# A change to a kernel

A Trainium2 kernel in raw Bass. Each change is traced through the code before it is run; then its result is given, and at the end why.

## The inputs

From the reference program:

~~~python
kernel_name = 'mk_vit_tower_d1_tok_img768_r4_5db87c'
~~~

The reference program's inputs, by name, type and shape:

~~~text
x: float32 [4, 3, 112, 112]
L0_tok_w: float32 [192, 3, 8, 8]
L0_tok_b: float32 [192]
L0_attn_qkv_w: float32 [576, 192]
L0_attn_qkv_b: float32 [576]
L0_attn_out_w: float32 [192, 192]
L0_attn_out_b: float32 [192]
L0_ffn_Wr: float32 [16, 192]
L0_ffn_W1: float32 [16, 192, 768]
L0_ffn_b1: float32 [16, 768]
L0_ffn_W2: float32 [16, 768, 192]
L0_ffn_b2: float32 [16, 192]
~~~

## The kernel

This version passes the check below. Parts that the changes do not touch are left out, as marked.

~~~python
from contextlib import ExitStack
import concourse.bass as bass
from concourse import mybir
F32 = mybir.dt.float32
BF16 = mybir.dt.bfloat16
U32 = mybir.dt.uint32
I32 = mybir.dt.int32
ALU = mybir.AluOpType
ACT = mybir.ActivationFunctionType
AX = mybir.AxisListType.X
P = 128
IMG = 4
TP = 98
NQ = 2 * TP
NT = 2 * IMG
TOK = NT * TP
D = 192
KC = 96
H, HD = 12, 16
PARTS = 3
# ... lines 21 to 27 stand in the diff
NOV = 12
ROW = D + 2
RING = 8
EOG = 4
LAST = NE - 1
W2R = FC * D + FC
HALF = P // 2
PAIRS = FC // 2
W1R = PAIRS * 3 * P
XS_LOADS = ((0, 4), (4, 10), (10, 16))
GATHERED, EARLY = 3, 2
# ... lines 39 to 45 stand in the diff
AWAKE_VALUES = 3
WARM_SCALES = 2
GROUP = 4
PROBS = 2 * GROUP
MAGIC = 12582912.0
BIG = 65536.0
LARGE = 1e30
EPS = 1e-5
BANKS = (5, 6, 7)
FILL_HEAD, FILL_TAIL = 4, 0
C_ID, C_MAGIC, C_EXPERT, C_E128, C_THR, C_TRI16, C_OVC, C_I12, C_LT = 0, 128, 140, 156, 172, 178, 434, 450, 462
C_PICK = C_LT + TP
C_N = C_PICK + H
def schedule():
    order = [(kind, 0, 0) for kind in ("A1", "A2", "A3", "S1", "S2")]
    order += [(kind, 1, 0) for kind in ("A1", "A2", "A3", "S1", "S2")]
    beside = {0: ("A1", 2), 2: ("A2", 2), 4: ("A3", 2), 6: ("S1", 2), 8: ("S2", 2)}
    for s in range(H):
        order.append(("B", 0, s))
# ... lines 65 to 77 stand in the diff
            beside[9], beside[11] = [("L", late)], [("E1", late), ("V", last)]
        done = 0
        for s in range(H):
            order.append(("C", b, s))
            if b + 1 < IMG:
                order += [("B", b + 1, done + i) for i in range(counts[s])]
                done += counts[s]
            order += [(kind, c, 0) for kind, c in beside.get(s, []) if 0 <= c < IMG]
    order += [("E2", late, 0), ("D1", last, 0), ("D2", last, 0), ("Q", late, 0), ("G", late, 0), ("E3", late, 0),
              ("D3", last, 0), ("L", last, 0), ("E1", last, 0), ("E2", last, 0), ("Q", last, 0), ("G", last, 0),
              ("E3", last, 0)]
    return order
def vit_block(nc, xp, wtok, tokb, wqkv, wout, wr, w1, w2, b2, consts, out):
    order = schedule()
    piece, free_from, users = {}, {bank: 0 for bank in BANKS}, {bank: 0 for bank in BANKS}
    for at, (kind, b, _) in enumerate(order):
        if kind in ("B", "C", "L", "G", "Q", "V", "S1", "S2", "R"):
            continue
        for i in range(2 if kind in ("A2", "D1") else 1):
            bank = min(BANKS, key=lambda x: free_from[x])
            if (kind, b) == ("E3", IMG - 1):
                bank = COUNTS_BANK
            assert free_from[bank] <= at + 1
            piece[kind, b, i] = bank, users[bank], len(piece)
            users[bank] += 1
            free_from[bank] = (order.index(("S2", b, 0)) if kind == "A2" else at) + 1
    with ExitStack() as ctx:
        def sb(name, shape, dt=F32):
            return ctx.enter_context(nc.sbuf_tensor(name, shape, dt))
        def sem(name):
            return ctx.enter_context(nc.semaphore(name))
        ps = ctx.enter_context(nc.psum_tensor("ps", [P, 8, 512], F32))
        halves_out = nc.dram_tensor("halves_out", (2 * TOK + (EOG + 1) * CAP, D), F32, kind="Internal").ap()
        slots = nc.dram_tensor("slots", ((NE + NOV) * CAP, ROW), F32, kind="Internal").ap()
        parts_out = nc.dram_tensor("parts_out", (IMG, PARTS, 2 * D, NQ), BF16, kind="Internal").ap()
        con = sb("con", [P, C_N])
        x_sb = sb("x_sb", [TP, 2 * TOK])
        warm = sb("warm", [P, 2])
        xq = sb("xq", [KC, 2, TOK], BF16)
        wt_sb = sb("wt_sb", [KC, 2 * D])
        wtq = sb("wtq", [KC, 2, D], BF16)
        amax = sb("amax", [KC, 2])
# ... lines 120 to 127 left out
        minus = sb("minus", [P, P], BF16)
# ... lines 129 to 135 left out
        xn1 = sb("xn1", [TP, NT, D])
        xnT = sb("xnT", [P, 2, NQ])
        token_room = sb("token_room", [P, TOK])
        pick_room = sb("pick_room", [P, TOK + 2])
        parts = sb("parts", [P, PARTS, TILES * NQ], BF16)
        room = sb("room", [P, 3 * H * NQ])
        qst, kst = (room[:, 3 * H * NQ // 2 * i:3 * H * NQ // 2 * (i + 1)].bitcast(BF16)
# ... lines 143 to 150 stand in the diff
        oT = sb("oT", [P, 2, 3, NQ])
        rec = sb("rec", [TP, 2, H])
        otok = sb("otok", [TP, 2, D])
        oTT = sb("oTT", [P, 2, NQ])
        rows = [sb(f"rows{k}", [TP, NT, ROW]) for k in range(2)]
        base = xn1
        xn2T = sb("xn2T", [P, 2, NQ])
# ... lines 158 to 179 left out
        def view(width):
            taken[0] += width
            return room[:, taken[0] - width:taken[0]]
        xs = view(NE * ROW).rearrange("p (e c) -> p e c", e=NE)
        xsT = view(9 * CAP).rearrange("p (b k n) -> p b k n", b=3, k=3)
        extra_hT = (parts[:, :, :].rearrange("p q n -> p (q n)")[:, 0:2 * FC * CAP].bitcast(F32)
                    .rearrange("p (m n) -> p m n", m=FC))
        xe = view(GATHERED * D).rearrange("p (e d) -> p e d", e=GATHERED)
        eo = view(2 * D).rearrange("p (b d) -> p b d", b=2)
        eog = view((EOG + 1) * D).rearrange("p (b d) -> p b d", b=EOG + 1)
# ... lines 190 to 193 left out
        one_hot, last_id = pick_room[:, 0:TOK], pick_room[:, TOK:TOK + 2]
        split_in = [x_sb[:, 0:NT * D].rearrange("p (t d) -> p t d", t=NT), h]
        extra_cmp = view(NE * NE)[0:TP, :]
        extra_e = view(3 * NE)[0:TP, :].rearrange("p (i e) -> p i e", i=3)
        extra_val = view(2 * NT * NE)[0:TP, :].rearrange("p (i t e) -> p i t e", i=2, t=NT)
        extra_sel = view(2 * NT * NE)[0:TP, :].rearrange("p (k t e) -> p k t e", k=2, t=NT)
        extra_slotf = view(2 * NT)[0:TP, :].rearrange("p (k t) -> p k t", k=2)
        extra_slot = view(2 * NT)[0:TP, :].bitcast(U32).rearrange("p (k t) -> p k t", k=2)
        extra_idf = view(NOV + 1)[0:1, :]
        extra_id = view(NOV + 1)[0:1, :].bitcast(I32)
        ident = con[:, C_ID:C_ID + P]
        con_in, x_in, wt_in, small_in, row_in, pad_in = (sem(n) for n in
            ("con_in", "x_in", "wt_in", "small_in", "row_in", "pad_in"))
        ring_in = [sem(f"ring_in{i}") for i in range(RING)]
        scales_ready, clipped, weights_quantised = sem("scales_ready"), sem("clipped"), sem("weights_quantised")
        dve_link, pool_link = sem("dve_link"), sem("pool_link")
        pool_set = sem("pool_set")
        padded = sem("padded")
        amax_ready, amax_turned, scale_diag, scale_spread, quantised = (sem(n) for n in
            ("amax_ready", "amax_turned", "scale_diag", "scale_spread", "quantised"))
        tok_done, h_ready, xn1_ready = sem("tok_done"), sem("h_ready"), sem("xn1_ready")
        misc_ready = sem("misc_ready")
        bank_read = {bank: sem(f"bank_read{bank}") for bank in BANKS}
        var_ready, rstd_ready = sem("var_ready"), sem("rstd_ready")
# ... lines 218 to 224 stand in the diff
            ("xn2_ready", "lexp_ready", "mask_ready", "slot_ready", "base_ready", "rows_ready"))
        halves_zeroed, scattered = sem("halves_zeroed"), sem("scattered")
        xs_in = [sem(f"xs_in{i}") for i in range(len(XS_LOADS))]
        t_done, xsT_ready, w1_done, gelu_done, w2_done, eo_ready, eog_ready = (sem(n) for n in
            ("t_done", "xsT_ready", "w1_done", "gelu_done", "w2_done", "eo_ready", "eog_ready"))
        added = [sem(f"added{i}") for i in range(EOG)]
        numbered, ids_known, chosen = sem("numbered"), sem("ids_known"), sem("chosen")
        halves_in = [sem(f"halves_in{c}") for c in range(IMG // 2)]
        last_sum, picked, summed, both_ready, out_ready, out_done = (sem(n) for n in
            ("last_sum", "picked", "summed", "both_ready", "out_ready", "out_done"))
        acc_ready, counted, counts_read, extra_known, extra_scattered = (sem(n) for n in
            ("acc_ready", "counted", "counts_read", "extra_known", "extra_scattered"))
        numbers_set, numbers_ready, outside_ready, within_ready, at_slot_ready, early_in = (sem(n) for n in
            ("numbers_set", "numbers_ready", "outside_ready", "within_ready", "at_slot_ready", "early_in"))
        extra_seen, extras_out = sem("extra_seen"), sem("extras_out")
        second_known, second_ready, gates_ready = sem("second_known"), sem("second_ready"), sem("gates_ready")
        extra_in, extra_turned, extra_x, extra_w1, extra_gelu, extra_w2, extra_sum, extra_out, extra_added = (
            sem(n) for n in ("extra_in", "extra_turned", "extra_x", "extra_w1", "extra_gelu", "extra_w2",
                             "extra_sum", "extra_out", "extra_added"))
        def load_of(e):
            return next(i for i, (first, end) in enumerate(XS_LOADS) if first <= e < end)
        block = ctx.enter_context(nc.Block())
        def bank_of(kind, b, i=0):
            return piece[kind, b, i][0]
        def bank_is_free(pe, kind, b, i=0):
            bank, turn, _ = piece[kind, b, i]
            if turn:
                pe.wait_ge(bank_read[bank], turn)
        def prob(n):
            return probs[n // GROUP % 2][:, n % GROUP]
        def computed(eng, kind, b, i=0):
            eng.wait_ge(misc_ready, piece[kind, b, i][2] + 1)
        def read_out(eng, kind, b, i=0):
            bank, turn, _ = piece[kind, b, i]
            eng.wait_ge(bank_read[bank], turn + 1)
        def freed_by(kind, b, i=0):
            return bank_read[piece[kind, b, i][0]]
# ... lines 262 to 267 left out
        def turned_in(bank):
            return ps[:, bank:bank + 2, 0:CAP].rearrange("p h (k n) -> p k h n", k=2)
# ... lines 270 to 277 left out
        def bring_half(eng, k):
# ... lines 279 to 282 left out
            for c in range(0, IMG, 2):
                at = TOK * k + NQ * c
                eng.dma_start(split_in[k][:, 2 * c:2 * c + 4, :],
                              halves_out[at:at + 2 * NQ, :].rearrange("(t p) d -> p t d", p=TP)
                              ).then_inc(halves_in[c // 2], 16)
        def store_out(eng, c):
            eng.wait_ge(out_ready, c + 1)
            eng.dma_start(out[NQ * c:NQ * (c + 1), :].rearrange("(t p) d -> p t d", p=TP),
                          base[:, 2 * c:2 * c + 2, :]).then_inc(out_done, 16)
        @block.sync
        def _(sp):
            sp.dma_start(x_sb[0:KC, :], xp).then_inc(x_in, 16)
# ... lines 295 to 301 left out
            def load_second(e):
                r = e % RING
                sp.dma_start(ring2[:, r, :], w2[e]).then_inc(ring_in[r], 16)
                sp.dma_start(ringb[:, r, :], b2[e:e + 1, :].to_broadcast([P, D])).then_inc(ring_in[r], 16)
# ... lines 306 to 310 left out
            def load_stacks(b):
                for p in range(PARTS):
                    sp.wait_ge(part_stored[p], 16 * (b + 1))
                    for i, stack in ((0, qst), (1, kst)):
# ... lines 315 to 318 left out
            for kind, b, s in order:
                if kind == "S2":
                    store_parts(b)
                if kind == "S2" and b < 3:
                    load_stacks(b)
                if kind == "R":
                    sp.wait_ge(st_done, H * (b - 2))
                    load_stacks(b)
                if kind == "C" and s % 3 == 1:
                    sp.wait_ge(st_done, H * b + s)
# ... lines 329 to 332 left out
                if kind == "E1" and b == 0:
                    sp.dma_start(halves_out[0:2 * TOK, :].rearrange("(t p) d -> p t d", p=TP),
                                 padrow[0:TP, 0, 0:D].unsqueeze(1).to_broadcast([TP, 2 * NT, D])
                                 ).then_inc(halves_zeroed, 16)
            sp.wait_ge(st_done, H * IMG)
# ... lines 338 to 340 left out
            for i, (first, end) in enumerate(XS_LOADS):
                sp.dma_start(xs[:, first:end, :],
                             slots[first * CAP:end * CAP, :].rearrange("(e p) c -> p e c", p=CAP)
# ... lines 344 to 348 left out
            def load_extra(i):
# ... lines 350 to 354 left out
                sp.dma_start(ringb[:, 0, :], b2[bass.ds(e, 1), :].to_broadcast([P, D])).then_inc(extra_in, 16)
# ... lines 356 to 370 left out
        def image(ap, b):
            return ap.rearrange("p (k n) -> p k n", k=2)[:, :, NQ * b:NQ * (b + 1)]
        @block.gpsimd
        def _(pool):
# ... lines 375 to 377 left out
            nc.gpsimd.iota(padrow[:, :, ROW - 1:ROW].bitcast(U32), pattern=[[CAP, EOG + 1], [0, 1]], base=2 * TOK,
                           channel_multiplier=1).then_inc(pool_set, 1)
            pool.wait_ge(pool_link, 1)
            for k in range(2):
                nc.gpsimd.tensor_copy(rows[k][:, :, ROW - 1:ROW].bitcast(U32),
                                      tokid[:, k, :].unsqueeze(2)).then_inc(pool_set, 1)
            nc.gpsimd.memset(vaug[:, :, :, :, HD:32], 1.0).then_inc(pool_set, 1)
# ... lines 385 to 397 stand in the diff
                nc.gpsimd.tensor_tensor(rstd[:, some], var[:, some], power[:, some], ALU.pow).then_inc(rstd_ready, 1)
            pool_links = [2]
            def link(ins):
                pool_links[0] += 1
                ins.then_inc(pool_link, 1)
                pool.wait_ge(pool_link, pool_links[0])
# ... lines 404 to 420 left out
            for kind, b, _ in order:
                if kind == "D3":
# ... lines 423 to 450 left out
            def extra_tile(i):
                pool.wait_ge(extra_out, i + 1)
                pool.sem_inc(extra_seen, 1)
# ... lines 454 to 460 left out
            pool.sem_inc(extras_out, 1)
        def bring_group(act, group):
            act.wait_ge(pv_done, group + 1)
            b = group // 3
            if b >= 2:
                computed(act, "D1", b - 2, 1)
            nc.scalar.copy(oT[:, b % 2, group % 3, :],
                           ps[:, 4, 0:NQ]).then_inc(oT_ready, 1)
        @block.scalar
        def _(act):
            act.dma_start(con[:, :], consts).then_inc(con_in, 16)
            act.wait_ge(pool_link, 2)
            nc.scalar.activation(warm[:, 0:1], padrow[:, 0, 0:1], ACT.Exp)
            act.dma_start(rowb[:, :], tokb.to_broadcast([TP, D])).then_inc(row_in, 16)
            act.wait_ge(pool_set, 1)
            for i in range(EOG):
                act.dma_start(slots[0:NE * CAP, :].rearrange("(t i p) c -> i p t c", i=EOG, p=CAP)[i],
                              padrow[:, i, :].unsqueeze(1).to_broadcast([P, NE // EOG, ROW])).then_inc(pad_in, 16)
            act.dma_start(slots[NE * CAP:(NE + NOV) * CAP, :].rearrange("(t p) c -> p t c", p=CAP),
                          padrow[:, EOG, :].unsqueeze(1).to_broadcast([P, NOV, ROW])).then_inc(pad_in, 16)
# ... lines 481 to 487 stand in the diff
                                     bias=con[0:KC, C_MAGIC:C_MAGIC + 1]).then_inc(quantised, 1)
            def take_parts(b, p):
                for i, (at, width) in enumerate(((0, XW), (XW, YW))):
                    if p == 0:
                        computed(act, "A2", b, i)
                        if b:
# ... lines 494 to 497 left out
                    nc.scalar.copy(parts[:, p, at:at + width],
                                   ps[:, bank_of("A2", b, i), 0:width]).then_inc(part_ready, 1)
                    if p == PARTS - 1:
                        act.wait_ge(part_ready, 2 * PARTS * b + 2 * p + i + 1)
                        act.sem_inc(freed_by("A2", b, i), 1)
            for kind, b, s in order:
                if kind in ("A1", "D2", "E1"):
                    pb = ps[0:KC, bank_of(kind, b), 0:2 * NQ].rearrange("p (k n) -> p k n", k=2)
                    computed(act, kind, b)
                if kind == "A1":
                    if b:
                        computed(act, "A3", b - 1)
                    nc.scalar.copy(xnT[0:KC, :, :], pb).then_inc(freed_by(kind, b), 1)
                if kind in ("A2", "S1", "S2"):
                    take_parts(b, ("A2", "S1", "S2").index(kind))
                if kind == "A3":
                    computed(act, kind, b)
# ... lines 515 to 518 left out
                    nc.scalar.copy(vaug[:, b % 3, :, :, 0:HD],
                                   ps[0:TP, bank_of(kind, b), 0:2 * D].rearrange("p (t h d) -> p t h d", t=2, h=H)
                                   ).then_inc(freed_by(kind, b), 1)
                if kind == "C":
                    n = H * b + s
                    act.wait_ge(st_done, n + 1)
                    if n >= PROBS:
                        act.wait_ge(pv_done, n // GROUP - 1)
                    nc.scalar.activation(prob(n),
                                         ps[0:TP, 2 + n % 2, 0:2 * NQ].rearrange("p (k n) -> p k n", k=2),
# ... lines 529 to 533 left out
                if kind == "D2":
                    if b:
                        read_out(act, "D3", b - 1)
                    nc.scalar.copy(oTT[0:KC, :, :], pb).then_inc(freed_by(kind, b), 1)
                if kind == "E1":
                    if b:
                        read_out(act, "E2", b - 1)
                    nc.scalar.copy(xn2T[0:KC, :, :], pb).then_inc(freed_by(kind, b), 1)
                    nc.scalar.copy(rows[1][:, 2 * b:2 * b + 2, 0:D], rows[0][:, 2 * b:2 * b + 2, 0:D]
                                   ).then_inc(rows_ready, 1)
                if kind == "Q":
                    read_out(act, "E2", b)
# ... lines 546 to 557 left out
            def later_tile(i):
                extra_first(i)
                act.wait_ge(extra_w2, 2 * i + 2)
                nc.scalar.copy(warm[0:1, 1:2], con[0:1, 0:1])
# ... lines 562 to 579 left out
        @block.vector
        def _(dve):
            links = [0]
            def link(ins):
                links[0] += 1
                ins.then_inc(dve_link, 1)
                dve.wait_ge(dve_link, links[0])
# ... lines 587 to 592 stand in the diff
            V.tensor_reduce(amax[:, 1:2], wt_sb[:, :], AX, ALU.max,
                            apply_absolute_value=True).then_inc(amax_ready, 1)
            dve.wait_ge(x_in, 16)
            V.tensor_reduce(amax[:, 0:1], x_sb[0:KC, :], AX, ALU.max,
                            apply_absolute_value=True).then_inc(amax_ready, 1)
            dve.wait_ge(amax_turned, 1)
            link(V.tensor_reduce(qs[:, 0:1], ps[0:2, 5, 0:KC], AX, ALU.max))
            link(V.tensor_scalar(qs[:, 1:2], qs[:, 0:1], 1e-8, 1.0 / 127.0, ALU.max, ALU.mult))
            V.tensor_scalar(qs[:, 2:4], con[0:2, C_ID:C_ID + 2], qs[:, 1:2], None, ALU.mult).then_inc(scale_diag, 1)
            dve.wait_ge(scale_spread, 1)
            link(V.tensor_copy(sc[:, 0:2], ps[:, 5, 256:258]))
            link(V.tensor_tensor(sc[:, 2:3], sc[:, 0:1], sc[:, 1:2], ALU.mult))
# ... lines 605 to 607 left out
            V.tensor_scalar(halves, halves, sc[0:KC, 4:5], 127.0, ALU.mult, ALU.min).then_inc(dve_link, 1)
            links[0] += 1
            for b in range(IMG):
                V.tensor_scalar(image(x_sb[0:KC, :], b), image(x_sb[0:KC, :], b), sc[0:KC, 3:4], 127.0,
                                ALU.mult, ALU.min).then_inc(dve_link, 1)
                links[0] += 1
                if b == 0:
                    dve.wait_ge(dve_link, links[0] - 1)
                    link(V.tensor_scalar(halves, halves, -127.0, MAGIC, ALU.max, ALU.add))
                    V.tensor_scalar(wtq[:, :, :], halves, MAGIC, None, ALU.subtract).then_inc(weights_quantised, 1)
                else:
                    dve.wait_ge(dve_link, links[0])
                V.tensor_scalar(image(x_sb[0:KC, :], b), image(x_sb[0:KC, :], b), -127.0, MAGIC,
                                ALU.max, ALU.add).then_inc(clipped, 1)
            def embed(b):
                dve.wait_ge(tok_done, b + 1)
                V.scalar_tensor_tensor(h[:, 2 * b:2 * b + 2, :],
                                       ps[0:TP, b, 0:2 * D].rearrange("p (t d) -> p t d", t=2), sc[0:TP, 2:3],
                                       rowb[:, :].unsqueeze(1).to_broadcast([TP, 2, D]),
                                       ALU.mult, ALU.add).then_inc(h_ready, 1)
# ... lines 628 to 636 left out
            def normalise(tiles, dst, done):
                for t in tiles:
                    V.tensor_scalar(dst[:, t, 0:D], h[:, t, :], mv[:, t, 0:1], rstd[:, t:t + 1],
                                    ALU.subtract, ALU.mult).then_inc(done, 1)
            def over_experts(ap):
                return ap.unsqueeze(2).to_broadcast([TP, 2, NE])
            def constant(c):
                return con[0:TP, c:c + NE].unsqueeze(1).to_broadcast([TP, 2, NE])
            def choose(b):
                t2 = slice(2 * b, 2 * b + 2)
                logits = ps[0:TP, bank_of("E2", b), 0:2 * NE].rearrange("p (t e) -> p t e", t=2)
# ... lines 648 to 653 left out
                link(V.tensor_tensor(oh[:, :, t2, :],
                                     con[0:TP, C_EXPERT:C_EXPERT + NE].unsqueeze(1).unsqueeze(1)
                                     .to_broadcast([TP, 2, 2, NE]),
                                     best_at[:, :, 0:2].rearrange("p t k -> p k t").unsqueeze(3)
                                     .to_broadcast([TP, 2, 2, NE]), ALU.is_equal))
# ... lines 659 to 661 left out
                V.tensor_tensor(lg[:, :, :], logits, over_experts(best[:, :, 0]),
                                ALU.subtract).then_inc(freed_by("E2", b), 1)
                V.tensor_tensor(second[:, :], best[:, :, 1], best[:, :, 0], ALU.subtract).then_inc(second_known, 1)
                if b >= EARLY:
                    dve.wait_ge(mask_ready, b + 1)
                    V.tensor_scalar(outside[:, b - EARLY, :, :], maskb[:, :, :], -BIG, BIG, ALU.mult,
                                    ALU.add).then_inc(outside_ready, 1)
            def weigh(b):
# ... lines 670 to 672 left out
                link(V.reciprocal(rows[0][:, t2, D:D + 1], lsum[:, :].unsqueeze(2)))
                dve.wait_ge(second_ready, b + 1)
                V.tensor_tensor(rows[1][:, t2, D:D + 1], rows[0][:, t2, D:D + 1], second_exp[:, :].unsqueeze(2),
                                ALU.mult).then_inc(gates_ready, 1)
            def ranks_of(b):
                return ps[0:TP, bank_of("E3", b), 0:2 * NE].rearrange("p (t e) -> p t e", t=2)
# ... lines 679 to 687 left out
            def read_ranks(b):
                t2 = slice(2 * b, 2 * b + 2)
                ranks = ranks_of(b)
                link(V.tensor_scalar(big[:, :, :], ranks, float(CAP), BIG, ALU.is_ge, ALU.mult))
                V.tensor_tensor(rkv[:, t2, :], ranks, constant(C_E128), ALU.add).then_inc(freed_by("E3", b), 1)
            def place(b):
                t2 = slice(2 * b, 2 * b + 2)
                read_out(dve, "E3", b)
                link(V.tensor_tensor(big[:, :, :], big[:, :, :], rkv[:, t2, :], ALU.add))
                for k in range(2):
                    last = V.tensor_tensor(sel[:, k, :, :], oh[:, k, t2, :], big[:, :, :], ALU.mult)
# ... lines 699 to 709 left out
                dve.wait_ge(h_ready, b + 1)
                moments(range(2 * b, 2 * b + 2))
            first_norm(IMG - 1)
            dve.wait_ge(numbers_set, 1)
            V.tensor_copy(slot_no, slot_int).then_inc(numbers_ready, 1)
            for kind, b, i in order:
                if kind == "B":
# ... lines 717 to 737 stand in the diff
                    for j in range(2):
                        computed(dve, kind, b, j)
                        heads = ps[0:TP, bank_of(kind, b, j), 0:3 * P].rearrange("p (h d) -> p h d", d=32)
                        link(V.reciprocal(rec[:, j, :], heads[:, :, HD]))
                        V.tensor_tensor(otok[:, j, :].rearrange("p (h d) -> p h d", h=H), heads[:, :, 0:HD],
                                        rec[:, j, :].unsqueeze(2).to_broadcast([TP, H, HD]),
                                        ALU.mult).then_inc(freed_by(kind, b, j), 1)
                if kind == "D3":
                    computed(dve, kind, b)
                    V.tensor_tensor(h[:, 2 * b:2 * b + 2, :],
                                    ps[0:TP, bank_of(kind, b), 0:2 * D].rearrange("p (t d) -> p t d", t=2),
                                    h[:, 2 * b:2 * b + 2, :], ALU.add).then_inc(freed_by(kind, b), 1)
                    read_out(dve, kind, b)
                    moments(range(2 * b, 2 * b + 2))
                if kind == "L":
# ... lines 753 to 759 left out
                if kind == "E2":
                    computed(dve, kind, b)
# ... lines 762 to 766 left out
                if kind == "E3":
                    computed(dve, kind, b)
# ... lines 769 to 793 left out
            def count_tiles():
                dve.wait_ge(counted, 1)
                V.tensor_tensor(cmp6, ps[0:TP, COUNTS_BANK, 0:NE].unsqueeze(2).to_broadcast([TP, NE, 6]),
                                con[0:TP, C_THR:C_THR + 6].unsqueeze(1).to_broadcast([TP, NE, 6]),
# ... lines 798 to 801 left out
                link(V.tensor_tensor(square, of.unsqueeze(1).to_broadcast([TP, NE, NE]),
                                     con[0:TP, C_TRI16:C_TRI16 + NE * NE].rearrange("p (e f) -> p e f", e=NE),
                                     ALU.mult))
                link(V.tensor_reduce(upto, square, AX, ALU.add))
                link(V.tensor_tensor(start, upto, of, ALU.subtract))
                link(V.scalar_tensor_tensor(start, start, float(CAP), con[0:TP, C_OVC:C_OVC + NE],
                                            ALU.mult, ALU.add))
            def find_extra():
                def all_tiles(ap):
                    return ap.unsqueeze(1).to_broadcast([TP, NT, NE])
                val, small = extra_val[:, 0, :, :], extra_val[:, 1, :, :]
                link(V.tensor_tensor(small, rkv[:, :, :], all_tiles(con[0:TP, C_E128:C_E128 + NE]), ALU.subtract))
                link(V.tensor_scalar(small, small, float(CAP), BIG, ALU.is_lt, ALU.mult))
# ... lines 815 to 838 left out
            def extra_tile(i):
# ... lines 840 to 846 left out
                V.tensor_scalar(eog[:, EOG, :], eo[:, 0, :], xs[:, 0, D:D + 1], None,
                                ALU.mult).then_inc(extra_out, 1)
# ... lines 849 to 851 left out
            def pick_last():
# ... lines 853 to 859 left out
                V.tensor_scalar(one_hot, one_hot, last_id[:, 0:1], xs[:, LAST, D:D + 1],
                                ALU.is_equal, ALU.mult).then_inc(chosen, 1)
# ... lines 862 to 868 left out
            for e in range(LAST):
# ... lines 870 to 883 left out
                V.tensor_scalar(eog[:, e % EOG, :], eo[:, e % 2, :], xs[:, e, D:D + 1], None,
                                ALU.mult).then_inc(eog_ready, 1)
# ... lines 886 to 897 left out
            for c, two in enumerate(pairs):
# ... lines 899 to 902 left out
            for c, two in enumerate(pairs):
# ... lines 904 to 911 left out
        def _(pe):
            mm, tr = nc.tensor.matmul, nc.tensor.transpose
            def stay_awake(count, bank):
                for _ in range(count):
                    mm(ps[:, bank, :], con[:, 0:64].bitcast(BF16), con[:, 0:256].bitcast(BF16), start=True, stop=True)
            def warm_up(columns):
                mm(ps[:, 7, 0:columns], ones[:, :], con[:, 0:columns], start=True, stop=True)
            pe.wait_ge(con_in, 16)
            pe.wait_ge(amax_ready, 2)
            tr(ps[0:2, 5, 0:KC], amax[:, :], ident[0:KC, 0:KC]).then_inc(amax_turned, 1)
            pe.wait_ge(scale_diag, 1)
            mm(ps[:, 5, 256:258], ones[0:2, :], qs[:, 2:4], start=True, stop=True).then_inc(scale_spread, 1)
# ... lines 924 to 926 left out
            for t in range(NT):
                if t % 2 == 0:
                    if t:
                        warm_up(P)
                    pe.wait_ge(quantised, t // 2 + 1)
                for k in range(2):
                    last = mm(ps[0:TP, t // 2, D * (t % 2):D * (t % 2 + 1)], xq[:, k, TP * t:TP * (t + 1)],
                              wtq[:, k, :], start=(k == 0), stop=(k == 1))
                if t % 2:
# ... lines 936 to 942 stand in the diff
                b = GROUP * group // H
                if kt == 0:
                    pe.wait_ge(exp_done, GROUP * (group + 1))
                    if GROUP * group % H == 0:
                        read_out(pe, "A3", b)
                    if group == 0:
# ... lines 949 to 951 left out
                for j in range(GROUP):
                    n = GROUP * group + j
                    last = mm(ps[32 * j:32 * j + 32, 4, 0:NQ], vaug[:, b % 3, kt, n % H, :],
                              prob(n)[:, kt, :], start=(kt == 0), stop=(kt == 1), skip_group_check=True)
                if kt == 1:
                    last.then_inc(pv_done, 1)
            def turned_scores(n):
                b, s = divmod(n, H)
# ... lines 960 to 968 stand in the diff
                    pe.wait_ge(bank_read[bank], users[bank])
                else:
                    pe.wait_ge(oT_ready, IMG * H // GROUP)
                pe.wait_ge(early_in, 16)
                for k in range(2):
                    mm(ps[:, bank, CAP * k:CAP * (k + 1)], xe[:, e, HALF * k:HALF * k + P], ident,
                       start=(k == 0), stop=False, skip_group_check=True)
            def gather_image(b, e):
                pe.wait_ge(at_slot_ready, 2 * (e + 1) if b == EARLY else 2 * (GATHERED + e + 1))
                for i in range(2):
                    for k in range(2):
                        last = mm(ps[:, GATHER_BANKS[e], CAP * k:CAP * (k + 1)],
                                  rows[0][:, 2 * b + i, HALF * k:HALF * k + P],
                                  at_slot[:, 2 * (b - EARLY) + i, CAP * e:CAP * (e + 1)], start=False,
                                  stop=(b == IMG - 1 and i == 1), skip_group_check=True)
                        if b == IMG - 1 and i == 1:
                            last.then_inc(t_done, 1)
            for kind, b, s in order:
                if kind in ("A1", "A3", "N", "D2", "D3", "E1", "E2", "E3"):
                    bank_is_free(pe, kind, b)
                    bank = bank_of(kind, b)
                if kind == "A1":
                    for t in range(2):
                        pe.wait_ge(xn1_ready, 2 * b + t + 1)
                        for k in range(2):
                            last = tr(ps[0:KC, bank, NQ * k + TP * t:NQ * k + TP * (t + 1)],
                                      xn1[:, 2 * b + t, KC * k:KC * (k + 1)], ident[0:TP, 0:TP])
                    last.then_inc(misc_ready, 1)
                if kind == "A2":
                    read_out(pe, "A1", b)
                    for i, tiles in ((0, (0, 1)), (1, (2,))):
                        bank_is_free(pe, kind, b, i)
                        for n, tile in enumerate(tiles):
                            for k in range(2):
                                last = mm(ps[:, bank_of(kind, b, i), NQ * n:NQ * (n + 1)],
                                          wqkv_sb[:, k, P * tile:P * (tile + 1)], xnT[:, k, :],
                                          start=(n == 0 and k == 0), stop=False, skip_group_check=True)
                        last.then_inc(misc_ready, 1)
                if kind in ("S1", "S2"):
                    p = ("S1", "S2").index(kind)
                    for i, (at, width) in enumerate(((0, XW), (XW, YW))):
                        pe.wait_ge(part_ready, 2 * PARTS * b + 2 * p + i + 1)
                        mm(ps[:, bank_of("A2", b, i), 0:width], minus[:, :], parts[:, p, at:at + width],
                           start=False, stop=(p == 1), skip_group_check=True).then_inc(rest_ready, 1)
                if kind == "A3":
                    for t in range(2):
                        for k in range(2):
                            last = mm(ps[0:TP, bank, D * t:D * (t + 1)], xnT[:, k, TP * t:TP * (t + 1)],
                                      wqkv_sb[:, k, 2 * D:3 * D], start=(k == 0), stop=(k == 1))
                    last.then_inc(misc_ready, 1)
                if kind == "B":
                    n = H * b + s
                    if s == 0:
# ... lines 1022 to 1055 stand in the diff
                    stay_awake(AWAKE_VALUES, FILL_TAIL)
                    values(IMG * H // GROUP - 1, 0)
                    values(IMG * H // GROUP - 1, 1)
                if kind == "D1":
                    for t in range(2):
                        bank_is_free(pe, kind, b, t)
                    for r in range(3):
                        pe.wait_ge(oT_ready, 3 * b + r + 1)
                        for t in range(2):
                            last = tr(ps[0:TP, bank_of(kind, b, t), P * r:P * (r + 1)],
                                      oT[:, b % 2, r, TP * t:TP * (t + 1)], ident)
                            if r == 2:
                                last.then_inc(misc_ready, 1)
                if kind == "D2":
                    for t in range(2):
                        read_out(pe, "D1", b, t)
                        for k in range(2):
                            last = tr(ps[0:KC, bank, NQ * k + TP * t:NQ * k + TP * (t + 1)],
                                      otok[:, t, KC * k:KC * (k + 1)], ident[0:TP, 0:TP])
                    last.then_inc(misc_ready, 1)
                if kind == "D3":
                    read_out(pe, "D2", b)
                    for t in range(2):
                        for k in range(2):
                            last = mm(ps[0:TP, bank, D * t:D * (t + 1)], oTT[:, k, TP * t:TP * (t + 1)],
                                      wo_sb[:, k, :], start=(k == 0), stop=(k == 1))
                    last.then_inc(misc_ready, 1)
                if kind == "E1":
                    for t in range(2):
                        pe.wait_ge(xn2_ready, 2 * b + t + 1)
                        for k in range(2):
                            last = tr(ps[0:KC, bank, NQ * k + TP * t:NQ * k + TP * (t + 1)],
                                      rows[0][:, 2 * b + t, KC * k:KC * (k + 1)], ident[0:TP, 0:TP])
                    last.then_inc(misc_ready, 1)
                if kind == "E2":
                    read_out(pe, "E1", b)
                    for t in range(2):
                        for k in range(2):
                            last = mm(ps[0:TP, bank, NE * t:NE * (t + 1)], xn2T[:, k, TP * t:TP * (t + 1)],
                                      wr_sb[:, k, :], start=(k == 0), stop=(k == 1))
                    last.then_inc(misc_ready, 1)
                if (kind, b) == ("D3", IMG - 1):
                    gather_early(0)
                stay_awake(AWAKE.get((kind, b), 0), FILL_HEAD if kind in ("A1", "A3", "S2") else FILL_TAIL)
                if (kind, b) == ("E2", IMG - 1):
                    gather_image(EARLY, 0)
                if kind == "E3":
# ... lines 1103 to 1105 left out
                    mm(ps[0:TP, bank, 0:NE], ltb[:, :], maskb[:, 0, :], start=True, stop=False)
                    mm(ps[0:TP, bank, 0:NE], onesb[:, :], acc[:, b, :], start=False, stop=True)
                    mm(ps[0:TP, bank, NE:2 * NE], ltb[:, :], maskb[:, 1, :], start=True, stop=False)
                    mm(ps[0:TP, bank, NE:2 * NE], onesb[:, :], maskb[:, 0, :], start=False, stop=False)
                    mm(ps[0:TP, bank, NE:2 * NE], onesb[:, :], acc[:, b, :], start=False,
                       stop=True).then_inc(misc_ready, 1)
            def count():
                pe.wait_ge(acc_ready, IMG)
                pe.wait_ge(bank_read[COUNTS_BANK], users[COUNTS_BANK])
                mm(ps[0:TP, COUNTS_BANK, 0:NE], onesb[:, :], acc[:, IMG, :], start=True, stop=True).then_inc(counted, 1)
            upper_lower = slice(0, HALF), slice(HALF, P)
            def turn(e, bank, done):
                for k in range(2):
                    for half, rows in enumerate(upper_lower):
                        last = tr(ps[:, bank + half, HALF * k:HALF * (k + 1)], xs[rows, e, HALF * k:HALF * k + P],
                                  ident[rows, rows])
# ... lines 1122 to 1138 left out
            def second(out_halves, hidden, r, m, done):
                for out_half, rows in zip(out_halves, upper_lower):
                    last = mm(out_half, hidden[rows, m, :], ring2[rows, r, D * m:D * (m + 1)],
# ... lines 1142 to 1144 left out
            def turn_extra(i):
                pe.wait_ge(extra_in, 64 * i + 64)
                for k in range(2):
                    last = tr(ps[:, 2, CAP * k:CAP * (k + 1)], xs[:, 0, HALF * k:HALF * k + P], ident)
# ... lines 1149 to 1207 left out
            for t in range(NT):
                last = mm(ps[0:TP, t // 2, D * (t % 2):D * (t % 2 + 1)], one_hot[:, TP * t:TP * (t + 1)],
                          eo[:, LAST % 2, :], start=True, stop=True)
                if t % 2:
                    last.then_inc(picked, 1)
def constants():
    import numpy as np
    c = np.zeros((P, C_N), np.float32)
    p = np.arange(P)
    c[:, C_ID:C_ID + P] = np.eye(P)
# ... lines 1218 to 1225 stand in the diff
    c[:, C_OVC:C_OVC + NE] = (NE - 1) * CAP - CAP * e
    c[:, C_I12:C_I12 + NOV] = np.arange(NOV)
    c[:, C_LT:C_LT + TP] = p[:, None] < np.arange(TP)[None, :]
    return c
def kernel(**inputs):
    import numpy as np
    import concourse.bacc as bacc
    from concourse import mybir as mb
    from concourse.bass_utils import run_bass_kernel_spmd as run
    a = {k: np.asarray(v) for k, v in inputs.items()}
    def chunks(m):
        return m.reshape(2, KC, m.shape[1]).transpose(1, 0, 2)
    def padded(m, bias=0.0):
        rows = np.zeros((P, 2, m.shape[1]), np.float32)
        rows[0:KC] = chunks(m)
        rows[KC, 0] = bias
# ... lines 1242 to 1244 left out
    upper = np.stack([thirds[0, 0], thirds[1, 0], thirds[2, 0]], axis=3)
    lower = np.stack([thirds[1, 1], thirds[2, 1], thirds[0, 1]], axis=3)
    w1 = np.concatenate([upper, lower], axis=1).reshape(NE, P, W1R)
    w2 = a["L0_ffn_W2"].reshape(NE, FC, P, D).transpose(0, 2, 1, 3).reshape(NE, P, FC * D)
    b1 = a["L0_ffn_b1"].reshape(NE, FC, P).transpose(0, 2, 1)
    order = np.arange(3 * D)
    order[:2 * D] = order[:2 * D].reshape(2, H, HD).transpose(0, 2, 1).reshape(-1)
    qkv_w, qkv_b = a["L0_attn_qkv_w"][order], a["L0_attn_qkv_b"][order]
    data = {
        "xp": chunks(x).reshape(KC, 2 * TOK),
        "wtok": chunks(a["L0_tok_w"].reshape(D, D).T).reshape(KC, 2 * D),
        "tokb": a["L0_tok_b"].reshape(1, D),
        "wqkv": padded(qkv_w.T, qkv_b),
        "wout": padded(a["L0_attn_out_w"].T, a["L0_attn_out_b"]),
        "wr": padded(a["L0_ffn_Wr"].T),
        "w1": w1,
        "w2": np.concatenate([w2, b1], axis=2),
# ... lines 1262 to 1266 left out
    for name, v in data.items():
        v = np.ascontiguousarray(v)
        arrays[name] = v
        args.append(nc.dram_tensor(name, v.shape, mb.dt.from_np(v.dtype), kind="ExternalInput").ap())
    args.append(nc.dram_tensor("out", (TOK, D), mb.dt.float32, kind="ExternalOutput").ap())
    vit_block(nc, *args)
    r = run(nc, [arrays], core_ids=[0])
    return r.results[0]["out"][:TOK].reshape(IMG, NQ, D)
~~~

## The check

Each version is built for the chip and then run in the instruction-level simulator with its race detector on. The run must end, and the outputs must be finite and agree with the reference within bounds. A version can fail by a data race, a semaphore race, a deadlock, NaN or inf, wrong values, a read of memory that it has not written, or a refusal by the build. The simulator fills memory that was never written with NaN and refuses most reads of bytes that still belong to an earlier tile. The race detector takes semaphore waits and drains, with what follows from them, as order. Queue order serves between TensorE's matmuls and transposes, except in the row-tile case below; on another engine it does not order a compute instruction's write after an earlier compute instruction's read, whatever the distance. It also counts as data races, when nothing orders them, two engines on one PSUM bank and 32-partition quadrant, reads included; two matmuls from different row tiles of one tiling mode into one bank and quadrant; and two Pool instructions in which different Q7 cores both read or both write the same 16 partitions, the cores being counted from each operand's start partition. A wait on an engine's compute instruction covers its earlier compute instructions. Most reads of SBUF or PSUM bytes last written under another tensor's name are refused, padding included.

## Change 1, to the kernel above

~~~diff
--- before.py
+++ after.py
@@ -21,7 +21,8 @@
 STACK = (((0, 1, 2), (3, 4), (5,)), ((0, 3, 5), (1, 4), (2,)))
 TILES = 3
 XW, YW = 2 * NQ, NQ
-LOW = 32
+MXW = 32
+HEAD_PIECES = ((0, 4), (4, 12))
 NE, FF = 16, 768
 FC = FF // P
 CAP = P
@@ -39,7 +40,7 @@
 GATHER_BANKS = (4, 6, 7)
 COUNTS_BANK = 5
 AWAKE = {("A1", 0): 2, ("A3", 1): 4, ("S2", 1): 6,
-         ("N", 0): 3, ("N", 1): 3, ("N", 2): 3, ("N", 3): 3,
+         ("N", 0): 3,
          ("D1", 3): 3, ("D2", 3): 1, ("D3", 3): 6, ("E1", 3): 1}
 AWAKE_TOKENS = 6
 AWAKE_GATHER = 2
@@ -65,13 +66,13 @@
         if s in beside:
             order.append((*beside[s], 0))
     order.append(("N", 0, 0))
-    counts = (2, 1, 1, 1, 1, 1, 1, 1, 1, 1, 1, 0)
+    counts = (2, 2, 1, 1, 1, 1, 1, 1, 1, 1, 0, 0)
     last, late = IMG - 1, IMG - 2
     for b in range(IMG):
         beside = {0: [("E1", b - 2)], 2: [("E2", b - 2), ("Q", b - 2)], 3: [("G", b - 2)], 4: [("D1", b - 1)], 5: [("E3", b - 2)],
-                  6: [("D2", b - 1)], 8: [("D3", b - 1)], 11: [("N", b + 1), ("L", b - 1)]}
+                  6: [("D2", b - 1)], 8: [("D3", b - 1)], 10: [("N", b + 1)], 11: [("L", b - 1)]}
         if b == 0:
-            beside = {1: [("A1", 3)], 3: [("A2", 3)], 5: [("S1", 3)], 7: [("S2", 3)], 11: [("N", 1), ("R", 3)]}
+            beside = {1: [("A1", 3)], 3: [("A2", 3)], 5: [("S1", 3)], 7: [("S2", 3)], 10: [("N", 1)], 11: [("R", 3)]}
         if b == 1:
             beside[3] = [("A3", 3)]
         if b == IMG - 1:
@@ -143,8 +144,10 @@
                     .rearrange("p (b h n) -> p b h n", b=3, h=H) for i in range(2))
         vaug = sb("vaug", [TP, 3, 2, H, 32])
         mx = sb("mx", [TP, 2, H])
-        mxp = sb("mxp", [P, 2, NQ], BF16)
-        pick = pick_room[:, 0:H * TP // 2].bitcast(BF16).rearrange("p (h n) -> p h n", h=H)
+        mx_parts = sb("mx_parts", [TP, 2, MXW], BF16)
+        minus_mx = sb("minus_mx", [P, NQ], BF16)
+        kst_keys = (room[KC:P, 3 * H * NQ // 2:3 * H * NQ]
+                    .rearrange("p (b h n) -> p b h n", b=3, h=H))
         prob_more = sb("prob_more", [TP, GROUP * 2 * NQ])
         probs = [half.rearrange("p (b k n) -> p b k n", b=GROUP, k=2)
                  for half in (x_sb[:, 0:GROUP * 2 * NQ], prob_more[:, :])]
@@ -218,7 +221,8 @@
         part_ready, rest_ready, stack_in = sem("part_ready"), sem("rest_ready"), sem("stack_in")
         part_stored = [sem(f"part_stored{p}") for p in range(PARTS)]
         vaug_ready, minus_ready, ltb_ready, copied = (sem(n) for n in ("vaug_ready", "minus_ready", "ltb_ready", "copied"))
-        mxp_ready, pick_ready, rows_zeroed = sem("mxp_ready"), sem("pick_ready"), sem("rows_zeroed")
+        mx_split, minus_ready_mx, mrow_ready, keys_set = (sem(n) for n in
+            ("mx_split", "minus_ready_mx", "mrow_ready", "keys_set"))
         s_done, mx_ready = sem("s_done"), sem("mx_ready")
         st_done, exp_done, pv_done, oT_ready = (sem(n) for n in ("st_done", "exp_done", "pv_done", "oT_ready"))
         xn2_ready, lexp_ready, mask_ready, slot_ready, base_ready, rows_ready = (sem(n) for n in
@@ -385,13 +389,13 @@
             nc.gpsimd.memset(power[:, :], -0.5).then_inc(pool_set, 1)
             nc.gpsimd.iota(slot_int, pattern=[[1, CAP]], base=0, channel_multiplier=0).then_inc(numbers_set, 1)
             pool.wait_ge(pool_set, 5)
-            nc.gpsimd.memset(mxp[:, :, :], 0.0).then_inc(padded, 1)
-            pool.wait_ge(padded, 1)
             for pad in (xnT, oTT, xn2T):
                 nc.gpsimd.memset(pad[KC:P, :, :], 1.0).then_inc(padded, 1)
-            pool.wait_ge(padded, 4)
-            nc.gpsimd.memset(room[KC:P, :], 0.0).then_inc(rows_zeroed, 1)
-            pool.wait_ge(rows_zeroed, 1)
+            pool.wait_ge(padded, 3)
+            pool.wait_ge(con_in, 16)
+            nc.gpsimd.tensor_copy(kst_keys, con[KC:P, C_PICK:C_PICK + H].unsqueeze(1).unsqueeze(3)
+                                  .to_broadcast([P - KC, 3, H, NQ // 2])).then_inc(keys_set, 1)
+            pool.wait_ge(keys_set, 1)
             def root(tiles, count):
                 pool.wait_ge(var_ready, count)
                 some = slice(tiles[0], tiles[-1] + 1)
@@ -481,7 +485,6 @@
             act.wait_ge(con_in, 16)
             nc.scalar.copy(ltb[:, :], con[0:TP, C_LT:C_LT + TP]).then_inc(ltb_ready, 1)
             nc.scalar.activation(minus[:, :], ident, ACT.Copy, scale=-1.0).then_inc(minus_ready, 1)
-            nc.scalar.copy(pick, con[:, C_PICK:C_PICK + H].unsqueeze(2).to_broadcast([P, H, TP])).then_inc(pick_ready, 1)
             for b in range(IMG):
                 act.wait_ge(clipped, b + 1)
                 nc.scalar.activation(xq[:, :, NQ * b:NQ * (b + 1)], image(x_sb[0:KC, :], b), ACT.Identity,
@@ -587,6 +590,7 @@
             V = nc.vector
             link(V.memset(ones[:, :], 1.0))
             link(V.memset(acc[:, 0, :], 0.0))
+            link(V.memset(mx_parts[:, :, :], 0.0))
             link(V.memset(onesb[:, :], 1.0))
             dve.wait_ge(con_in, 16)
             dve.wait_ge(wt_in, 16)
@@ -717,21 +721,28 @@
                     n = H * b + i
                     dve.wait_ge(s_done, n + 1)
                     if i == 0 and b:
-                        read_out(dve, "N", b - 1)
+                        dve.wait_ge(mx_split, b)
                     V.tensor_reduce(mx[:, i // 6, 2 * (i % 6):2 * (i % 6) + 2],
                                     ps[0:TP, n % 2, 0:2 * NQ].rearrange("p (h n) -> p h n", h=2),
                                     AX, ALU.max).then_inc(mx_ready, 1)
                 if kind == "N":
+                    dve.wait_ge(mx_ready, H * (b + 1))
+                    if b:
+                        computed(dve, kind, b - 1)
+                    link(V.tensor_copy(mx_parts[:, :, 0:H], mx[:, :, :]))
+                    V.tensor_tensor(mx_parts[:, :, H:2 * H], mx[:, :, :], mx_parts[:, :, 0:H],
+                                    ALU.subtract).then_inc(mx_split, 1)
                     computed(dve, kind, b)
-                    if b >= 2:
-                        dve.wait_ge(st_done, H * (b - 1))
-                    maxima = ps[0:H, bank_of(kind, b), 0:NQ]
-                    V.tensor_scalar(mxp[0:H, b % 2, :], maxima, -1.0, None, ALU.mult).then_inc(mxp_ready, 1)
-                    dve.wait_ge(mxp_ready, 2 * b + 1)
-                    V.scalar_tensor_tensor(mxp[LOW:LOW + H, b % 2, :], maxima, -1.0, mxp[0:H, b % 2, :], ALU.mult,
-                                           ALU.subtract).then_inc(mxp_ready, 1)
-                    dve.wait_ge(mxp_ready, 2 * b + 2)
-                    dve.sem_inc(freed_by(kind, b), 1)
+                    if b:
+                        dve.wait_ge(mrow_ready, len(HEAD_PIECES) * b)
+                    if b >= 3:
+                        dve.wait_ge(st_done, H * (b - 2))
+                    V.tensor_copy(minus_mx[KC:P, :], ps[KC:P, bank_of(kind, b), 0:NQ]).then_inc(freed_by(kind, b), 1)
+                    read_out(dve, kind, b)
+                    for begin, end in HEAD_PIECES:
+                        V.tensor_copy(qst[KC:P, b % 3, begin:end, :],
+                                      minus_mx[KC:P, :].unsqueeze(1).to_broadcast([P - KC, end - begin, NQ])
+                                      ).then_inc(mrow_ready, 1)
                 if kind == "D1":
                     if b:
                         read_out(dve, "D2", b - 1)
@@ -936,7 +947,7 @@
                     last.then_inc(tok_done, 1)
             stay_awake(AWAKE_TOKENS, FILL_HEAD)
             pe.wait_ge(small_in, 48)
-            pe.wait_ge(padded, 4)
+            pe.wait_ge(padded, 3)
             pe.wait_ge(minus_ready, 1)
             pe.wait_ge(ltb_ready, 1)
             def values(group, kt):
@@ -960,9 +971,9 @@
                 if n >= 2:
                     pe.wait_ge(exp_done, n - 1)
                 for kt in range(2):
-                    mm(ps[0:TP, 2 + n % 2, NQ * kt:NQ * (kt + 1)],
-                       kst[:, b % 3, s, TP * kt:TP * (kt + 1)], qst[:, b % 3, s, :],
-                       start=(kt == 0), stop=False, skip_group_check=True)
+                    last = mm(ps[0:TP, 2 + n % 2, NQ * kt:NQ * (kt + 1)],
+                              kst[:, b % 3, s, TP * kt:TP * (kt + 1)], qst[:, b % 3, s, :], start=True, stop=True)
+                last.then_inc(st_done, 1)
             def gather_early(e):
                 bank = GATHER_BANKS[e]
                 if bank in BANKS:
@@ -1022,34 +1033,28 @@
                         pe.wait_ge(stack_in, 16 * 12 * (b + 1))
                     if n == 0:
                         pe.wait_ge(h_ready, IMG)
-                        pe.wait_ge(rows_zeroed, 1)
                     if n >= 2:
                         pe.wait_ge(mx_ready, n - 1)
                     qt = s // 6
                     for j in range(2):
                         hd = 2 * (s % 6) + j
-                        last = mm(ps[0:TP, n % 2, NQ * j:NQ * (j + 1)], qst[:, b % 3, hd, TP * qt:TP * (qt + 1)],
-                                  kst[:, b % 3, hd, :], start=True, stop=True)
+                        last = mm(ps[0:TP, n % 2, NQ * j:NQ * (j + 1)], qst[0:KC, b % 3, hd, TP * qt:TP * (qt + 1)],
+                                  kst[0:KC, b % 3, hd, :], start=True, stop=True)
                     last.then_inc(s_done, 1)
                 if kind == "N":
-                    turned_scores(H * b)
-                    pe.wait_ge(mx_ready, H * (b + 1))
+                    pe.wait_ge(mx_split, b + 1)
                     for t in range(2):
-                        last = tr(ps[0:H, bank, TP * t:TP * (t + 1)], mx[:, t, :], ident[0:TP, 0:TP])
+                        last = mm(ps[KC:P, bank, TP * t:TP * (t + 1)], mx_parts[:, t, :], minus[0:TP, 0:TP],
+                                  start=True, stop=True)
                     last.then_inc(misc_ready, 1)
-                    turned_scores(H * b + 1)
                 if kind == "C":
                     n = H * b + s
-                    if s == 0:
-                        pe.wait_ge(mxp_ready, 2 * b + 2)
                     if n == 0:
-                        pe.wait_ge(pick_ready, 1)
-                    if s >= 2:
-                        turned_scores(n)
-                    last = mm(ps[0:TP, 2 + n % 2, 0:2 * NQ].rearrange("p (k n) -> p k n", k=2), pick[:, s, :],
-                              mxp[:, b % 2, :].unsqueeze(1).to_broadcast([P, 2, NQ]),
-                              start=False, stop=True, skip_group_check=True)
-                    last.then_inc(st_done, 1)
+                        pe.wait_ge(keys_set, 1)
+                    for i, (begin, end) in enumerate(HEAD_PIECES):
+                        if s == begin:
+                            pe.wait_ge(mrow_ready, len(HEAD_PIECES) * b + i + 1)
+                    turned_scores(n)
                     if n >= GROUP and n % GROUP in (1, 2):
                         values(n // GROUP - 1, n % GROUP - 1)
                 if kind == "V":
@@ -1218,8 +1223,9 @@
     c[:, C_MAGIC] = -MAGIC
     e = np.arange(NE)
     c[:, C_EXPERT:C_EXPERT + NE] = e
+    two_ones = np.array([0x3F803F80], np.uint32).view(np.float32)[0]
     for h in range(H):
-        c[(h, LOW + h), C_PICK + h] = 1.0
+        c[(KC + h, KC + H + h), C_PICK + h] = two_ones
     c[:, C_E128:C_E128 + NE] = CAP * e
     c[:, C_THR:C_THR + 6] = CAP * np.arange(1, 7)
     c[:, C_TRI16:C_TRI16 + NE * NE] = (e[None, :] <= e[:, None]).reshape(-1)
~~~

### Trace

1. Hunks in order.
- `LOW` is replaced by `MXW = 32` and `HEAD_PIECES`.
- `AWAKE` loses N1 to N3.
- `counts` becomes (2,2,1,…,1,0,0); N(b+1) moves to slot 10, R3 stays in slot 11.
- `mxp` and `pick` go. New: `mx_parts` [98,2,32] bf16, `minus_mx` [128,196] bf16, `kst_keys`, an fp32 view of `room[96:128]`.
- Semaphores `mx_split`, `minus_ready_mx`, `mrow_ready`, `keys_set` replace three old ones.
- Pool: the `mxp` and `room[KC:P, :]` memsets go; a copy into `kst_keys` is added.
- ACT: the `pick` copy goes.
- DVE: memset of `mx_parts`; new B wait; N splits `mx`, copies the bank into `minus_mx`, then into `qst[KC:P]`.
- PE: `padded` 3; `turned_scores` closes its groups and raises `st_done`; B uses rows 0:96; N is a matmul into `ps[KC:P, bank]`; C waits on `keys_set` and `mrow_ready`.
- Constants: `C_PICK` columns at rows 96+h and 108+h.

2. Schedule. `counts` sums to 2+2+8 = 12, so B(b+1, 11) follows C(b, 9) and N(b+1) follows C(b, 10). All twelve B steps precede N. R3 follows C(0, 11); SP waits `st_done >= 12`, raised by C(0, 11). B(3, 0) follows C(2, 0) and needs `stack_in` 768, supplied by R3 long before. Bank assignment: N at slot 10; no A2 bank is held then (S2(3) at slot 7 for b=0), so the assert holds.

3. Shapes. `room` width is 3·12·196 = 7056 fp32; `kst` is columns 3528:7056. `kst_keys` is [32,3,12,98], as 3528/36 = 98, matching the broadcast [32,3,12,98]. Each fp32 word 0x3F803F80 is two bf16 ones, a normal float, so the copy preserves it. `kst[96+h, b, h, :]` and `kst[108+h, b, h, :]` are 1, all other rows of 96:128 are 0. The write is under the name `room`.

4. Values. N computes `mx_parts[:, t, :].T @ minus[0:98,0:98]`: out[m, q] = −mx_parts[q, t, m], K = 98, M = 32, N = 98, both operands bf16. Rows 96..107 hold −hi, 108..119 −lo, 120..127 zero from the memset. Each value is bf16, so the copy to `minus_mx` is exact. In `turned_scores`, out[key, q] sums over 128 rows `kst[p, key]·qst[p, q]`, adding −hi[q,s] − lo[q,s]. Query index `TP*t + q` matches `mx[:, t, h]`, whose index i//6 is the query tile. The second `start=True` at kt=1 clears bits only, not data (the Trainium skill, "PSUM — Partial Sum Buffer"); no later matmul accumulates there, so both halves stay right. The same holds for N's two matmuls.

5. Unwritten rows after the removed memset. B now reads only rows 0:96, which six stack parts of 16 rows fill. C reads `qst[96:128, b%3, s]`, written by N(b) pieces 0:4 and 4:12, and `kst[96:128]`, fully written by Pool. The destination of `load_stacks` is left out. Later views of `room` on rows 96:128 formerly had zeros; now every byte of those rows is written anyway: `kst` half by Pool, `qst` half for buffers 0, 1, 2 by N(0..2). Nothing unwritten remains.

6. Legality. Matmul output at partition 96 with 32 partitions is already used by `values` for j=3; K = 98 rounds to the full row range. DVE `tensor_tensor` has both SBUF inputs at partition 0, mixed fp32 and bf16. PSUM read `ps[96:128]` to SBUF 96:128 is one quadrant. Pool does not touch PSUM; both operands start at 96, so cores line up.

7. Pool neighbours. Before: the three memsets on [96:128] are closed by `pool.wait_ge(padded, 3)`. After: `pool.wait_ge(keys_set, 1)` precedes `root`. Earlier Pool instructions (iota into `padrow`, `slot_int`, copies) versus the memsets on `pad[KC:P]`: cores count from the start partition, so partitions 96:112 are written by core 0 here and core 6 in a full-width instruction. The removed `pool.wait_ge(padded, 1)` followed the full-width `mxp` memset, and it also covered the `slot_int` iota, since a wait covers earlier instructions.

8. That removed wait needs following. The lines now read: `memset(power…).then_inc(pool_set, 1)`; `iota(slot_int, …).then_inc(numbers_set, 1)`; `pool.wait_ge(pool_set, 5)`; `memset(pad[KC:P, :, :], 1.0)`. `pool_set` increments: padrow iota 1, two `rows` copies 2 and 3, `vaug` memset 4, `power` memset 5. So `wait_ge(pool_set, 5)` covers everything up to `power`, but the `slot_int` iota is issued after it and raises only `numbers_set`, which Pool does not wait on in the printed lines. In the passing code the next Pool instruction was the `mxp` memset from partition 0, where cores coincide with the iota's, and `wait_ge(padded, 1)` then ordered the iota before the memsets starting at 96. Now the iota write and `memset(xnT[96:128])` are adjacent with nothing between.

9. Do they share 16 partitions on different cores? The pad memset writes partitions 96:112 with core 0 and 112:128 with core 1, counted from its start. The declaration of `slot_int` is left out. Its use is visible in part: `slot_no` is copied from it and likely feeds `at_slot[:, …]`, which contracts against `rows[0]` with TP = 98 token partitions, so a per-partition copy of 0..127 is needed on at least 98 partitions; `channel_multiplier=0` gives the same row on every partition. With 98 or 128 partitions from 0, core 6 writes partitions 96 onward. The check counts two Pool instructions in which different cores both write the same 16 partitions as a race when nothing orders them, without regard to bytes. The paired waits in the passing code (`pool_set` 5, `padded` 1, `padded` 4, `rows_zeroed`) around every change of start partition fit that rule. The Trainium skill, "GPSIMD Engine Reference", states that consecutive Pool instructions form no barrier between cores. The pair is unordered on every schedule, at the start of the kernel.

10. DVE orders. `mx` overwrite at B(b, 0): `wait_ge(mx_split, b)` covers both reads of N(b−1). `mx_parts` overwrite: `computed(dve, "N", b-1)`. `minus_mx` overwrite: `mrow_ready >= 2b`. `qst[96:, b%3]` overwrite at b=3: `st_done >= 12` covers C(0). The read of `minus_mx` follows `read_out`. N reads `mx` after `mx_ready >= 12(b+1)`. All close.

11. PE orders. N(b) waits `mx_split >= b+1`, which DVE raises before `computed(N, b)`; no cycle. C(b, 0) waits `mrow_ready` 2b+1, C(b, 4) 2b+2. Banks 2/3: `exp_done >= n-1` kept. `padded` now reaches exactly 3. `st_done` still rises once per C, 48 in all. Later reuse of `room` follows `st_done >= 48`, which implies `mrow_ready` 8 and `keys_set`.

12. DVE writes to `qst[96:128]` against `load_stacks` DMAs into rows below 96 are disjoint by step 5, as far as the printed stack layout shows.

13. Weighing. Values, counts and the new cross-engine orders close. The one finding is steps 8 and 9: removing `pool.wait_ge(padded, 1)` leaves the `slot_int` iota unordered with the memsets that start at partition 96. It rests on the partition count of `slot_int`, inferred from its use. A data race on the Pool cores is forecast, met early in the run.

Verdict before the run: it fails with a data race (chance of passing: 17 in 100).

### Result

The version failed with a data race.

~~~text
RaceCondition: Serialization hazard (Pool instruction with Q7 core 6 writing SBUF partitions 96-111 then Pool instruction with Q7 core 0 writing SBUF partitions 96-111): the earlier instruction is Pool instruction #13 and engine Pool is only synchronized with Pool instructions through #12 when the current instruction issues; two Q7 cores both reading, or both writing, the same 16 SBUF partitions at the same time can corrupt data and hang the Pool engine (seen on trn2 hardware). Make the Pool engine wait for the earlier instruction's completion before it issues the current one.
Earlier instruction:
I-344 :  PL Iota out=[dt.int32@token_room_set:[[784, 98], [1, 128]]] pattern=[[1, 128]] base=0 channel_multiplier=0  update:S[numbers_set]++1
Current instruction:
I-346 :  PL Memset wait:S[pool_set]>=5 out=[dt.float32@xnT_set+37632:[[392, 32], [1, 392]]] mode=Const constant=1065353216  update:S[padded]++1
~~~

## Trying a fix

Steps 8 and 9 found this fault: instruction #13 is the `slot_int` iota on 98 partitions, which raises `numbers_set`; the wait `pool_set>=5` orders Pool only through #12, so core 6 meets core 0 of the `xnT` memset on partitions 96-111. Pool must wait for `numbers_set`.

~~~diff
--- before.py
+++ after.py
@@ -390,4 +390,5 @@
             nc.gpsimd.iota(slot_int, pattern=[[1, CAP]], base=0, channel_multiplier=0).then_inc(numbers_set, 1)
             pool.wait_ge(pool_set, 5)
+            pool.wait_ge(numbers_set, 1)
             for pad in (xnT, oTT, xn2T):
                 nc.gpsimd.memset(pad[KC:P, :, :], 1.0).then_inc(padded, 1)
~~~

Waiting for the iota's own increment also covers every earlier Pool instruction, so the memsets from partition 96 start ordered. `numbers_set` is raised before the wait and DVE still waits for the same 1, so no count changes and no cycle appears. The next changes of start partition are closed by `padded` 3 and `keys_set`. The risk left is a second fault hidden by this early stop, in the reused rows or left-out lines; the trace's other orders close. Chance of passing: 84 in 100.

The patched version passed the check.

The run confirms that the added wait cures the race in the simulator; the patched version was not run on a chip. It gives up only the overlap of the iota with the memsets. Issuing the iota before the `power` memset would also serve, as `pool_set` 5 would then cover it. The forecast's "next changes of start partition are closed by `padded` 3 and `keys_set`" is inexact: `padded` 3 stands between instructions that all start at 96.

## Why change 1 failed

The deciding rule comes from the check: when nothing orders two Pool instructions, different Q7 cores, counted from each operand's start partition, that both write the same 16 partitions race, whatever the bytes. Before the change, `pool.wait_ge(padded, 1)` on the `mxp` memset from partition 0 covered the iota too. The Trainium skill, "GPSIMD Engine Reference", agrees that consecutive Pool instructions are no barrier.

On a chip, the message says, such a pair can corrupt data and hang the Pool engine, as seen on trn2 hardware.

The trace in hindsight. Steps 8 and 9 decided it, and both findings hold. One aside in step 9 does not fit the code: of the four waits it lists around changes of start partition, only `padded` 1 and `rows_zeroed` stand at such a change, since `pool_set` 5 stands between the iota and the `mxp` memset, both from partition 0, and `padded` 4 between memsets that all start at 96; the finding does not rest on it. Step 9 inferred the partition count of `slot_int` from its use, and the message settles it at 98. Steps 5 and 12 rested on the unprinted destination of `load_stacks`; the patched version keeps those lines and passes, so in the simulator no unwritten read or unordered overlap arises there. No second fault showed.

To carry over. When a change deletes a wait in the Pool queue, with or without the instruction it waited on, list which earlier Pool instructions that wait also covered. Then check each pair of Pool instructions that is now unordered, adjacent or not, for different Q7 cores, counted from each operand's start partition, that both write, or both read, the same 16 partitions.
